# A change to a kernel

A Trainium2 kernel in raw Bass. Each change is traced through the code before it is run; then its result is given, and at the end why.

## The inputs

From the reference program:

~~~python
kernel_name = 'mk_prb_d1_jaxref_r4_78d7f6'
_drawn_inputs = setup_inputs
def setup_inputs(seed: int=0):
    np.random.seed(seed)
    _w = jnp.asarray
    def _L0_attn_setup():
        import jax, jax.numpy as jnp
        import numpy as np
        D_MODEL = 256
        D_STATE = 16
        D_CONV = 4
        EXPAND = 2
        D_INNER = D_MODEL * EXPAND
        B_SZ = 2
        SEQ = 1024
        key = jax.random.key(seed)
        ks = jax.random.split(key, 11)
        rn = lambda i, shape, scale=1.0: jax.random.normal(ks[i], shape, jnp.float32) * scale
        return {'x': rn(0, (B_SZ, SEQ, D_MODEL)), 'W_in': rn(1, (D_MODEL, D_INNER), D_MODEL ** (-0.5)), 'b_in': rn(2, (D_INNER,), 0.01), 'conv_w': rn(3, (D_INNER, 1, D_CONV), 0.1), 'conv_b': rn(4, (D_INNER,), 0.01), 'A': rn(5, (D_STATE, D_STATE), 0.1), 'Bp': rn(6, (D_STATE,)), 'Cp': rn(7, (D_STATE,)), 'Dp': rn(8, (1,)), 'W_out': rn(9, (D_INNER, D_MODEL), D_INNER ** (-0.5)), 'b_out': rn(10, (D_MODEL,), 0.01)}
    _L0_attn_in = _L0_attn_setup()
    def _L0_ffn_setup():
        import jax, jax.numpy as jnp
        import numpy as np
        NUM_HEADS = 16
        TOP_K = 2
        key = jax.random.key(seed)
        ks = jax.random.split(key, 5)
        B, S, D, E = (4, 512, 256, 8)
        scale = 0.02
        return {'x': jax.random.normal(ks[0], (B, S, D), dtype=jnp.float32), 'W_qkv': jax.random.normal(ks[1], (D, 3 * D), dtype=jnp.float32) * scale, 'b_qkv': jnp.zeros((3 * D,), dtype=jnp.float32), 'W_gate': jax.random.normal(ks[2], (D, E), dtype=jnp.float32) * scale, 'b_gate': jnp.zeros((E,), dtype=jnp.float32), 'W_experts': jax.random.normal(ks[3], (E, D, D), dtype=jnp.float32) * scale, 'b_experts': jnp.zeros((E, D), dtype=jnp.float32)}
    _L0_ffn_in = _L0_ffn_setup()
    _d = {'L0_attn_x': _L0_attn_in['x'], 'L0_attn_W_in': _L0_attn_in['W_in'], 'L0_attn_b_in': _L0_attn_in['b_in'], 'L0_attn_conv_w': _L0_attn_in['conv_w'], 'L0_attn_conv_b': _L0_attn_in['conv_b'], 'L0_attn_A': _L0_attn_in['A'], 'L0_attn_Bp': _L0_attn_in['Bp'], 'L0_attn_Cp': _L0_attn_in['Cp'], 'L0_attn_Dp': _L0_attn_in['Dp'], 'L0_attn_W_out': _L0_attn_in['W_out'], 'L0_attn_b_out': _L0_attn_in['b_out'], 'L0_ffn_W_qkv': _L0_ffn_in['W_qkv'], 'L0_ffn_b_qkv': _L0_ffn_in['b_qkv'], 'L0_ffn_W_gate': _L0_ffn_in['W_gate'], 'L0_ffn_b_gate': _L0_ffn_in['b_gate'], 'L0_ffn_W_experts': _L0_ffn_in['W_experts'], 'L0_ffn_b_experts': _L0_ffn_in['b_experts']}
    _x0 = _d['L0_attn_x']
    _d['L0_attn_x'] = jax.random.normal(jax.random.fold_in(jax.random.key(seed), 1), (8, 512, 256), dtype=_x0.dtype)
    del _x0
    return _d
def setup_inputs(seed=0):
    import zlib
    import numpy as np
    out = dict(_drawn_inputs(seed))
    spreads = {'L0_ffn_b_qkv': (0.0, 0.1),
     'L0_ffn_b_gate': (0.0, 0.273),
     'L0_ffn_b_experts': (0.0, 0.361)}
    factors = {'L0_attn_b_in': 8.0, 'L0_attn_b_out': 6.082, 'L0_ffn_W_qkv': 4.433}
    for name, (base, spread) in spreads.items():
        noise = np.random.default_rng([zlib.crc32(name.encode()), seed]).standard_normal(out[name].shape)
        drawn = base * np.exp(spread * noise) if base else spread * noise
        out[name] = jnp.asarray(drawn.astype(out[name].dtype))
    for name, factor in factors.items():
        out[name] = (out[name] * factor).astype(out[name].dtype)
    return out
~~~

## The kernel

This version passes the check below. Parts that the changes do not touch are left out, as marked.

~~~python
from collections import namedtuple
from contextlib import ExitStack
import concourse.bass as bass
from concourse import mybir
F32 = mybir.dt.float32
F32R = mybir.dt.float32r
ALU = mybir.AluOpType
ACT = mybir.ActivationFunctionType
AX = mybir.AxisListType
NB = 8
NG = 4 * NB
# ... lines 12 to 17 stand in the diff
W_E = (W_E0, W_E1, W_E2, W_E3)
Unit = namedtuple("Unit", "kind b i t read bank use frees item before")
COST = {"T": 0.45, "V": 0.75, "Q": 1.42, "Z": 2.05, "Y": 1.42, "C": 0.45, "M": 1.42, "O": 1.5, "B": 0.25, "D": 1.42,
        "X": 0.15, "P": 0.45}
VECTOR = {"T": {1: 0.7}, "V": {1: 0.2}, "Q": {1: 0.8}, "Z": {1: 1.4}, "P": {1: 0.7}, "X": {1: 0.3},
          "Y": {2: 1.1, 3: 1.1, 4: 1.1, 5: 1.1, 6: 0.85}}
WANTED = {("T", i): -30 for i in range(2)}
WANTED.update({("V", i): -30 for i in range(4)})
WANTED.update({("Z", i): -20 for i in range(2)})
WANTED.update({("Q", i): -30 for i in range(4)})
WANTED.update({("Y", i): 4 * i - 8 for i in range(4)})
# ... lines 29 to 39 stand in the diff
    todo = [(k, b, i) for b in range(NB) for k, i in WANTED if b == 0 or k != "B"]
    todo = sorted((u for u in todo if u not in at), key=lambda u: 32 * u[1] + WANTED[u[0], u[2]])
    vector = [1.25 * (0 <= t < STEPS) for t in range(END + 40)]
    def load(kind, b, i, t):
        for k, us in VECTOR.get(kind, {}).items():
            vector[t + k] += us
        if (kind, i) == ("V", 3):
            for k in (3, 4, 5, 6):
                vector[t + k] += 0.6
    def after(key, k):
# ... lines 50 to 56 stand in the diff
            return max(after(("T", b, 1), 1), 32 * b - 10 if i < 2 else 32 * b + 6 if b else 7)
        if kind == "B":
            return 5
        if kind == "Z":
            return max(xh[b] + 5, 4) if b in xh else END
        if kind == "Y":
            t = after(("Z", b, 1), 1) if i == 0 else after(("Y", b, i - 1), 4)
            return max(t, after(("B", 0, 3), 1)) if b == 0 else t
        if kind in "CM":
            return after(("V", b, 3), 8 if kind == "M" else 9)
        return max(after(("Y", b, i // 2 * 2 + 1), 9), after(("C", b, 0), 1))
# ... lines 68 to 74 stand in the diff
        spent = min(spent, 0.0) + max(left / max(last - t, 1), vector[t]) - fixed(t) - sum(COST[u[0]] for u in row)
        for u in row:
            load(*u, t)
        g, rest = divmod(t - 8, 8)
        if rest == 0 and 0 <= g < NG:
            row.append(("X", g // 4, g))
            load(*row[-1], t)
            spent -= COST["X"]
        g, rest = divmod(t - LAG - 9, 8)
        if rest == 0 and 0 <= g < NG:
            row.append(("P", g // 4, g))
            load(*row[-1], t)
            spent -= COST["P"]
        while spent > 0:
# ... lines 89 to 92 left out
            for u in [u, ("Z", u[1], 1)] if u[0] == "Z" else [u]:
                row.append(u)
                at[u] = t
                spent -= COST[u[0]]
# ... lines 97 to 100 left out
            if u[0] == "Y" and u[2] == 3:
                xh[u[1] + 1] = max(ln[u[1] + 1] + 5, t + 1)
                ln[u[1] + 2] = max(32 * u[1] + 64 - 29, xh[u[1] + 1] + 1)
                for k, us in ((0, 1.2), (1, 1.2), (3, 0.85), (4, 0.85)):
                    vector[ln[u[1] + 2] + k] += us
    assert not todo, todo
    for b in range(NB):
        assert max(at["Q", b, 0], at["Q", b, 1]) < 32 * b - 5 + 7 * (b == 0)
        assert max(at["Q", b, 2], at["Q", b, 3]) < 32 * b + 11
        assert b == 0 or at["C", b - 1, 0] < at["V", b, 3] + 6
        assert b < 2 or at["M", b - 2, 15] < at["V", b, 3] + 6
        assert b == 0 or xh[b - 1] + 4 < ln[b] + 5 and at["T", b - 1, 1] < ln[b] + 3
    units, n, item, uses, frees, held = {}, 0, 0, [0] * 3, [0] * 3, [None] * 3
    used, free = [-9] * 3, [-9] * 3
    for t, row in steps.items():
        units[t] = []
        for k, (kind, b, i) in enumerate(row):
# ... lines 118 to 123 left out
            if kind == "Z":
                free[bank] = END if i == 0 else t
                if i == 1:
                    free[units[t][-1].bank] = t
            item += 2 * (kind in "MO")
            held[bank] = u
            units[t].append(u)
# ... lines 131 to 137 stand in the diff
        ("c", "POOL", 5), ("h0", "POOL", 5), ("h1", "POOL", 5), ("l", "DVE", 6)]
ON = {name: on for name, on, _ in GATE}
def gate_at(t, engine):
    for b in range(NB):
        for name, on, late in GATE:
            if on == engine and UNIT["V", b, 3].t + 1 + late == t:
# ... lines 144 to 148 left out
def store_at(b):
    return max(UNIT["P", b, 4 * b + 3].read + 1, UNIT["M", b, 15].read + 2, UNIT["O", b, 3].read + 2)
# ... lines 151 to 155 left out
def program(nc, x, wqk, bqk, wqk0, bqk0, wvg, bv, bg, win, bin_, cw, cwt, cb, A, AT_, Bp, Cp, Dp, wout, bout, wexp, bexp, out):
    ctx = ExitStack()
    with ctx:
        def sb(name, shape, dt=F32):
            return ctx.enter_context(nc.sbuf_tensor(name, shape, dt))
        def sem(name):
            return ctx.enter_context(nc.semaphore(name))
        def F(ap):
            return ap.bitcast(F32)
        PS = [ctx.enter_context(nc.psum_tensor(f"PS{i}", [128, 512], F32)) for i in range(4)]
        OB, FB = PS[0], PS[1:4]
        SB = ctx.enter_context(nc.psum_tensor("SB", [128, 2, 512], F32))
        TB = ctx.enter_context(nc.psum_tensor("TB", [128, 2, 512], F32))
        qst = sb("qst", [128, 3, 2, 512], F32R)
        kst = sb("kst", [128, 3, 2, 512], F32R)
        Pt = sb("Pt", [128, NP, 2, 512])
        uc = sb("uc", [128, 2, 512])
        with ExitStack() as start:
            raw2 = start.enter_context(nc.sbuf_tensor("raw2", [128, 2, 512], F32))
            raw3 = start.enter_context(nc.sbuf_tensor("raw3", [128, 2, 512], F32))
            tiny = start.enter_context(nc.sbuf_tensor("tiny", [128, 4, 512], F32))
            kprow = start.enter_context(nc.sbuf_tensor("kprow", [128, 768], F32))
            halves = start.enter_context(nc.sbuf_tensor("halves", [128, 2, 256], F32R))
            sst = start.enter_context(nc.sbuf_tensor("sst", [128, 512], F32R))
# ... lines 180 to 193 left out
        wouth = sb("wouth", [128, 4, 256], F32R)
        woutl = sb("woutl", [128, 4, 256], F32R)
        weh = sb("weh", [128, 2, 2048], F32R)
        wel = sb("wel", [128, 2, 2048], F32R)
        Rh = sb("Rh", [128, 640], F32R)
        Rl = sb("Rl", [128, 640], F32R)
        Bt = sb("Bt", [128, 4, 512])
        V = sb("V", [128, 2, 4, 16, 17])
        acc = sb("acc", [128, 3, 4, 256])
        xn = sb("xn", [128, 4, 256])
        xh = sb("xh", [128, 1024], F32R)
# ... lines 205 to 224 left out
        at = sb("at", [128, 256])
# ... lines 226 to 233 left out
        sraw = tiny[0:68, 0, :]
        bwr = tiny[0:68, 1, :]
        cbr = tiny[0:68, 2, :]
        binr = tiny[0:68, 3, :]
        bst = halves[0:68, :, :].rearrange("p a c -> p (a c)")
# ... lines 239 to 246 left out
        Rraw = ys[:, :, :].rearrange("p a c -> p (a c)")[:, 0:640]
# ... lines 248 to 253 left out
        s_c = [sem(f"const_in{i}") for i in range(12)]
# ... lines 255 to 259 left out
        s_bt, s_srs = sem("bias_rows_in"), sem("step_rows_in")
# ... lines 261 to 267 left out
        s_ex, s_mh, s_ot = sem("exp_done"), sem("max_hi"), sem("ot_copied")
        s_xTh, s_V, s_qkh, s_zh = sem("xT_hi"), sem("V_copied"), sem("qk_hi"), sem("z_hi")
        s_th, s_yh, s_xh, s_mc = sem("tanh_done"), sem("y_hi"), sem("x_hi"), sem("mt_filled")
        s_pm0, s_Rh, s_bh = sem("decay_done"), sem("R_hi"), sem("b_hi")
        s_dh, s_sh, s_wh = sem("first_stack_hi"), sem("step_rows_hi"), sem("bias_products_hi")
        s_lo = [sem(f"w_lo{i}") for i in range(9)]
        s_init = sem("vector_init")
        s_mx = sem("max_done")
        s_bn, s_ag, s_ve, s_xn = sem("bn_done"), sem("aggr_done"), sem("var_done"), sem("xn_done")
        s_cv, s_y, s_rc = sem("conv_taps"), sem("y_done"), sem("recip_done")
        s_kv, s_kp, s_Rl = sem("krylov_copied"), sem("kernel_row"), sem("R_lo")
        s_bw, s_bl = sem("bias_products"), sem("b_lo")
        s_kz, s_dl, s_sl = sem("krylov_zeroed"), sem("first_stack_lo"), sem("bias_stacks_lo")
# ... lines 281 to 283 left out
        s_xl, s_yl, s_mt, s_ad = sem("x_lo"), sem("y_lo"), sem("mt_added"), sem("att_added")
# ... lines 285 to 287 left out
        stages = [
            (mt[:, :, :].rearrange("p a c -> p (a c)").rearrange("p (k n) -> p k n", k=2), wqk, wqkh[:, :, :], wqkl[:, :, :], 1.0),
            (Pt[:, 1, :, :].rearrange("p a c -> p (a c)")[:, 0:528].rearrange("p (k n) -> p k n", k=2), wvg,
             wvh[:, :, :], wvl[:, :, :], 1.0),
# ... lines 292 to 298 stand in the diff
        ]
        small = [
            (am[:, 0, :], A), (am[:, 1, :], AT_), (V0[0:16, 0:1], Bp.rearrange("(p o) -> p o", o=1)),
# ... lines 302 to 306 left out
        C_A, C_AT, C_BP, C_CP, C_DP, C_BQ, C_BG, C_CW, C_D0, C_CR, C_CC, C_BQ0 = range(12)
        def full(kind, b, i):
            u = UNIT[kind, b, i]
            return s_full[u.bank], u.use
        def freed(kind, b, i):
            u = UNIT[kind, b, i]
# ... lines 313 to 323 left out
        def half_stack(e, g, h, s):
# ... lines 325 to 328 left out
            else:
                e.wait_ge(s_pad, 2 * g + 2)
                e.wait_ge(*full("D", 0, 3))
            src = slice(p, p + 32)
            for w, stack, low in ((0, qst, 2), (1, kst, 1)):
                e.wait_ge(s_qkh, 4 * b + 2 * half + w + 1)
                for k in [n for n in range(3) if n != low] + [low]:
# ... lines 336 to 338 left out
                    e.dma_start(F(stack[dst, r, :, :]), F((qkl if k == low else qkh)[src, w, :])).then_inc(s, 16)
        def shifted_rows(e, k, s):
            p = (0, 64, 8, 72, 16, 80, 24, 88)[k]
            src = kp[p:p + 1, :]
            e.dma_start(Rraw[16 * k:16 * k + 16, :],
                        bass.AP(src.tensor, src.offset + 128 - 16 * k, [[src.ap[0][0], 1], [-1, 16], [1, 640]])).then_inc(s, 16)
        def step_rows(e, p, s):
# ... lines 346 to 351 stand in the diff
            def three(P, pairs, start=True, stop=True):
                n, k, ins = 3 * len(pairs), 0, None
                for (lh, ll), (rh, rl) in pairs:
# ... lines 355 to 358 left out
            def unit(u):
# ... lines 360 to 362 left out
                if u.kind == "X":
                    e.wait_ge(s_mx, 8 * i + 8)
# ... lines 365 to 371 left out
                elif u.kind == "T":
# ... lines 373 to 378 left out
                elif u.kind == "V":
                    if i == 0:
                        e.wait_ge(*freed("T", b, 1))
                        if b == 0:
                            e.wait_ge(s_lo[W_VG], 1)
# ... lines 384 to 386 left out
                elif u.kind == "Q":
                    half, w = divmod(i, 2)
                    if i == 0:
                        e.wait_ge(*freed("T", b, 1))
                        if b == 0:
                            e.wait_ge(s_lo[W_QK], 1)
# ... lines 393 to 395 left out
                elif u.kind == "D":
                    if i == 0:
                        e.wait_ge(*freed("T", 0, 1))
                        e.wait_ge(s_lo[W_Q0], 1)
# ... lines 400 to 402 left out
                elif u.kind == "Z":
                    if i == 0:
                        e.wait_ge(s_xl, 4 * b + 4)
                        if b == 0:
                            e.wait_ge(s_Rl, 1)
# ... lines 408 to 413 left out
                elif u.kind == "Y":
                    if i == 0:
                        e.wait_ge(*freed("Z", b, 1))
                        if b == 0:
                            e.wait_ge(s_lo[W_IN], 1)
# ... lines 419 to 425 left out
                elif u.kind == "M":
                    a, e2 = i % 4, i // 4
                    if b == 0 and a == 0:
                        e.wait_ge(s_lo[W_E[e2]], 1)
# ... lines 430 to 432 left out
                elif u.kind == "O":
                    half, a2 = divmod(i, 2)
                    if a2 == 0:
                        e.wait_ge(s_yl, 4 * b + 2 * half + 2)
                        if half == 0:
                            e.wait_ge(*freed("C", b, 0))
                            if b == 0:
                                e.wait_ge(s_be, 48)
                                e.wait_ge(s_lo[W_OUT], 4)
                    for a in (2 * a2, 2 * a2 + 1):
# ... lines 443 to 446 left out
                        ins = three(o, [((yh[:, 2 * half + k, ts], yl[:, 2 * half + k, ts]),
                                         (wouth[:, 2 * half + k, :], woutl[:, 2 * half + k, :])) for k in range(2)],
                                    start=(half == 1))
                elif u.kind == "B":
                    if i == 0:
                        e.wait_ge(s_sl, 2)
                    ins = e.matmul(P[:, :], bst[:, 128 * i:128 * i + 128], sst[0:68, :], start=True, stop=True)
                ins.then_inc(s_full[u.bank], 1)
            def krylov(s):
                P = TB[:, s % 2, :]
                m = 1 << s
                pw, pt = Pm[:, s % 2, 0:17], Pm[:, s % 2, 17:34]
                if s == 0:
                    e.wait_ge(s_pm0, 2)
                    for c in (C_BP, C_D0, C_CR, C_CC):
                        e.wait_ge(s_c[c], 16)
                else:
                    e.wait_ge(s_kv, 2 * s)
                ins = e.matmul(P[0:17, 0:m], pt, V0[:, 0:m], start=True, stop=True)
                if s < 8:
                    e.matmul(P[0:17, 256:273], pt, pw, start=True, stop=True)
                    ins = e.matmul(P[0:17, 273:290], pw, pt, start=True, stop=True)
                ins.then_inc(s_kx, 1)
            def score(t):
                g, a, jj = t // 8, t % 8 // 2, t % 2
                if t:
                    e.wait_ge(s_mx, t)
                if t in (0, 1):
                    e.wait_ge(*freed("D", 0, 2 * t + 1))
                elif t % 8 == 0:
                    e.wait_ge(*stacked(g))
                for h in range(2):
                    rows = slice(64 * h, 64 * h + 48)
                    ins = e.matmul(SB[:, h, :], qst[rows, g % 3, jj, 128 * a:128 * a + 128], kst[rows, g % 3, jj, :],
                                   start=True, stop=True)
# ... lines 482 to 489 stand in the diff
                if t % 8 == 0:
# ... lines 491 to 497 stand in the diff
                g, a = m // 4, m % 4
                e.wait_ge(s_ex, 2 * m + 2)
                if a == 0:
# ... lines 501 to 507 left out
                for j in range(4):
                    ins = e.matmul(OB[32 * j:32 * j + 17, :], V[:, g // 4 % 2, a, 4 * (g % 4) + j, :],
                                   Pt[:, (2 * m + j % 2) % NP, j // 2, :], start=(a == 0), stop=(a == 3))
                ins.then_inc(s_PV, 1)
            def idle_turns(n):
                for _ in range(n):
# ... lines 514 to 520 stand in the diff
            for t in range(-1, END):
                if 0 <= t < STEPS:
                    score(t)
                if LAG <= t < STEPS + LAG:
                    turned(t - LAG)
                m, odd = divmod(t - LAG - 2, 2)
                if odd == 0 and 0 <= m < STEPS // 2:
                    values(m)
                for u in AT[t]:
                    unit(u)
                    if t == -1:
# ... lines 532 to 537 stand in the diff
                        e.matmul(TB[:, 1, :], ct, V0[:, :], start=True, stop=True).then_inc(s_kr, 1)
                if 0 <= t < 8 and not AT[t]:
                    idle_turns(4)
        @block.scalar
        def _(e):
            def split(w):
                stg, src, hi, lo, sc = stages[w]
                e.wait_ge(s_w[w], 16)
                e.activation(hi, stg, ACT.Copy, scale=sc).then_inc(s_hi[w], 1)
            def mt_copy(item, P, scale=None):
                if item >= NM:
                    e.wait_ge(s_mt, item - NM + 1)
                elif item == 0:
                    e.wait_ge(s_lo[W_QK], 1)
                if scale is None:
                    return e.copy(mt[:, item % NM, :], P)
                return e.activation(mt[:, item % NM, :], P, ACT.Copy, scale=scale)
            def unit(u):
# ... lines 556 to 559 left out
                if u.kind == "X":
                    if i:
                        e.wait_ge(*max_rows(i - 1))
                    e.copy(mh[:, :], P[0:16, 0:128]).then_inc(s_mh, 1)
                elif u.kind == "T":
                    if b == 1 and i == 0:
                        e.wait_ge(s_lo[W_E2], 1)
                        e.wait_ge(s_lo[W_E3], 1)
                    e.copy(xTh[b % 2][:, i, :], P[:, :]).then_inc(s_xTh, 1)
                elif u.kind == "V":
                    if b >= 2 and i == 0:
                        e.wait_ge(s_PV, 16 * (b - 1))
                    e.copy(V[:, b % 2, i, :, 0:16], P[:, 0:256].rearrange("p (h d) -> p h d", h=16)).then_inc(s_V, 1)
                elif u.kind == "Q":
                    half, w = divmod(i, 2)
                    g = 4 * b + 2 * half
                    if w == 0:
                        if g:
                            e.wait_ge(*stacked(g - 1))
                        else:
                            e.wait_ge(s_c[C_BQ], 16)
                    m = 2 * w + half
                    e.activation(qkh[:, w, :], P[:, :], ACT.Identity, bias=bq[:, m:m + 1]).then_inc(s_qkh, 1)
                elif u.kind == "D":
                    jj, w = divmod(i, 2)
                    if i == 0:
                        e.wait_ge(s_c[C_BQ0], 16)
                    if w == 0:
                        e.activation(qst[:, 0, jj, :], P[:, :], ACT.Identity, bias=bq0[:, jj:jj + 1]).then_inc(s_dh, 2)
                    else:
                        e.wait_ge(s_pad, 2)
                        for h in range(2):
                            r = slice(64 * h, 64 * h + 48)
                            e.activation(kst[r, 0, jj, :], P[r, :], ACT.Identity,
                                         bias=bq0[r, 2 + jj:3 + jj]).then_inc(s_dh, 1)
                elif u.kind == "Z":
                    e.wait_ge(*full("Z", b, 0))
                    for f in range(2):
                        e.copy(zh[:, f, :], FB[UNIT["Z", b, f].bank][:, :]).then_inc(s_zh, 1)
                elif u.kind == "Y":
# ... lines 600 to 607 stand in the diff
                        e.wait_ge(*full("O", b - 1, 1))
                    e.copy(cT[:, :], P[0:72, :]).then_inc(s_free[u.bank], 1)
                elif u.kind == "M":
# ... lines 611 to 619 left out
                elif u.kind == "B":
                    if i == 0:
                        e.wait_ge(s_lo[W_E0], 1)
                        e.wait_ge(s_lo[W_E1], 1)
                    e.copy(Bt[:, i, :], P[:, :]).then_inc(s_free[u.bank], 1)
            def tanh(b, d):
# ... lines 626 to 631 left out
                e.activation(th[:, :], ys[:, d % 2, :], ACT.Tanh, scale=0.5).then_inc(s_th, 1)
            def y_hi(b, d):
# ... lines 634 to 638 left out
                e.copy(yh[:, d, :], th[:, :]).then_inc(s_yh, 1)
            def x_hi(b, a):
# ... lines 641 to 643 left out
                e.copy(xhn[:, a, :], xn[:, a, :]).then_inc(s_xh, 1)
            def krylov(s):
                P = TB[:, s % 2, :]
                m = 1 << s
                e.wait_ge(s_kx, s + 1)
                if s < 8:
                    e.copy(Pm[:, (s + 1) % 2, :], P[0:17, 256:290]).then_inc(s_kv, 1)
                e.copy(V0[:, m:2 * m], P[0:17, 0:m]).then_inc(s_kv, 1)
            def at_start(t):
# ... lines 653 to 683 stand in the diff
            e.wait_ge(s_c[C_AT], 16)
            for k in range(2):
                e.activation(Pm[0:16, 0, 17 * k:17 * k + 16], am[:, k, :], ACT.Tanh).then_inc(s_pm0, 1)
            for s in range(2):
                krylov(s)
            split(W_Q0)
# ... lines 690 to 697 stand in the diff
                    if T >= NP:
# ... lines 699 to 705 stand in the diff
                    if g:
                        e.wait_ge(*full("P", (g - 1) // 4, g - 1))
                    else:
                        e.wait_ge(s_kr, 1)
                    e.copy(ot[:, :], OB[:, :]).then_inc(s_ot, 1)
                for u in late(t):
                    unit(u)
                    if t == -1:
                        for s in KRYLOV.get((u.kind, u.i), ()):
                            krylov(s)
# ... lines 716 to 721 stand in the diff
                        e.copy(kp[:, 256:768], TB[:, 1, :]).then_inc(s_kp, 1)
                        e.wait_ge(s_kp, 1)
                        e.wait_ge(s_c[C_DP], 16)
# ... lines 725 to 734 left out
                for b, name in gate_at(t, "ACT"):
                    e.wait_ge(*gate_done(b, "s"))
                    e.activation(G[:, 1, :, :], G[:, 0, :, :], ACT.Exp).then_inc(s_gate["ACT"], 1)
                at_start(t)
        @block.vector
        def _(e):
            def split(w):
                stg, src, hi, lo, sc = stages[w]
                e.wait_ge(s_hi[w], 1)
                if w == W_OUT:
                    for a in range(4):
                        e.scalar_tensor_tensor(out=lo[:, a, :], in0=stg[:, a, :], scalar=sc, in1=F(hi)[:, a, :],
                                               op0=ALU.mult, op1=ALU.subtract).then_inc(s_lo[w], 1)
                else:
                    e.tensor_tensor(lo, stg, F(hi), ALU.subtract).then_inc(s_lo[w], 1)
            def conv(b, d, s):
                y, v, n = ys[:, d % 2, :], uc[:, d % 2, :], 4 * b + d
                if s == 0:
# ... lines 753 to 755 left out
                    else:
                        e.wait_ge(s_Rl, 1)
                        if n == 0:
                            e.wait_ge(s_c[C_CW], 16)
# ... lines 760 to 768 left out
            def unit(u):
                P, b, i = FB[u.bank], u.b, u.i
                if u.kind == "X":
                    e.wait_ge(s_mh, i + 1)
                    ins = e.tensor_tensor(ml[:, :], P[0:16, 0:128], F(mh[:, :]), ALU.subtract)
                elif u.kind == "P":
                    return normalise(i)
                elif u.kind == "T":
                    e.wait_ge(s_xTh, 2 * b + i + 1)
                    ins = e.tensor_tensor(xTl[b % 2][:, i, :], P[:, :], F(xTh[b % 2][:, i, :]), ALU.subtract)
                elif u.kind == "V":
                    e.wait_ge(s_V, 4 * b + i + 1)
                    if i == 0:
                        if b:
                            e.wait_ge(*gate_done(b - 1, "c"))
                        else:
                            e.wait_ge(s_c[C_BG], 16)
                    ins = e.tensor_tensor(G[:, 0, i, :], P[:, 256:264], bgb[:, :], ALU.add)
                elif u.kind == "Q":
                    half, w = divmod(i, 2)
                    m = 2 * w + half
                    e.wait_ge(s_qkh, 4 * b + i + 1)
                    ins = e.scalar_tensor_tensor(out=qkl[:, w, :], in0=P[:, :], scalar=bq[:, m:m + 1],
                                                 in1=F(qkh[:, w, :]), op0=ALU.add, op1=ALU.subtract)
                elif u.kind == "Z" and i == 1:
                    for f in range(2):
                        v = UNIT["Z", b, f]
                        e.wait_ge(s_zh, 2 * b + f + 1)
                        e.tensor_tensor(zl[:, f, :], FB[v.bank][:, :], F(zh[:, f, :]),
                                        ALU.subtract).then_inc(s_free[v.bank], 1)
                    return
                elif u.kind == "D":
                    jj, w = divmod(i, 2)
                    stack = (qst, kst)[w]
                    for h in range(2):
                        r = slice(64 * h + 32 - 32 * w, 64 * h + 48 - 32 * w)
                        e.wait_ge(s_dh, 2 * i + 2 if w == 0 else 2 * i + h + 1)
                        ins = e.scalar_tensor_tensor(out=stack[r, 0, jj, :], in0=P[r, :],
                                                     scalar=bq0[r, 2 * w + jj:2 * w + jj + 1],
                                                     in1=F(stack[r, 0, jj, :]), op0=ALU.add, op1=ALU.subtract)
                        if h == 0:
                            ins.then_inc(s_dl, 1)
                else:
                    return
                ins.then_inc(s_free[u.bank], 1)
            def normalise(g):
# ... lines 815 to 823 left out
                e.tensor_tensor(at[:, :].rearrange("p (a c) -> p a c", c=16), O4[:, :, 0:16],
                                rc[:, :].unsqueeze(2).to_broadcast([128, 16, 16]),
                                ALU.mult).then_inc(s_free[u.bank], 1)
            def gate(b, name):
                def bc(v):
                    return v.unsqueeze(2).to_broadcast([128, 4, 8])
                def after(*names):
                    for k in names:
                        e.wait_ge(*gate_done(b, k))
                src = 2 if name in ("x0", "q0") else 0
                if name == "m":
                    for a in range(4):
                        e.wait_ge(*freed("V", b, a))
# ... lines 837 to 846 left out
                elif name[0] == "q":
                    after("x" + name[1])
                    ins = e.tensor_tensor(G[:, 3, :, :], G[:, src, :, :], bc(g4[:, 3, :]), ALU.is_ge)
                elif name[0] == "y":
                    after("w" + name[1])
                    ins = e.tensor_reduce(g4[:, 4, :], G[:, 3, :, :], AX.X, ALU.max)
                elif name[0] == "k":
                    after("y" + name[1])
                    ins = e.tensor_tensor(G[:, 4 + int(name[1]), :, :], G[:, 3, :, :], bc(g4[:, 4, :]), ALU.is_equal)
                elif name == "d":
                    after("k0")
                    ins = e.scalar_tensor_tensor(out=G[:, 0, :, :], in0=G[:, 4, :, :], scalar=-2.0, in1=G[:, 2, :, :],
                                                 op0=ALU.mult, op1=ALU.add)
                else:
                    after("h0", "h1")
                    if b == 0:
                        e.wait_ge(s_init, 4)
                    ins = e.tensor_tensor(cst[:, :, 20:28], cpad[:, b % 2, :, :], F(cst[:, :, 0:8]), ALU.subtract)
                ins.then_inc(s_gate["DVE"], 1)
            def layer_norm(b, k):
                if 0 <= k < 4:
# ... lines 868 to 872 left out
                    e.bn_stats(st6[:, k, :], acc[:, b % 3, k, :]).then_inc(s_bn, 1)
                    e.wait_ge(s_bn, 4 * b + k + 1)
                    e.bn_aggr(mv[:, k, :], st6[:, k, :]).then_inc(s_ag, 1)
                if k == 3:
                    e.wait_ge(s_ag, 4 * b + 4)
                    e.tensor_scalar(ve[:, :], mv[:, :, 1], 1e-5, None, ALU.add).then_inc(s_ve, 1)
                if 5 <= k < 9:
                    a = k - 5
                    if a == 0:
                        e.wait_ge(s_rs, b + 1)
                        if b:
                            e.wait_ge(s_xl, 4 * b)
                            e.wait_ge(*full("T", b - 1, 1))
# ... lines 886 to 912 stand in the diff
                e.wait_ge(s_S, t + 1)
                if t % 8 == 0 and g >= 2:
                    e.wait_ge(*full("X", (g - 2) // 4, g - 2))
                e.tensor_reduce(mx[:, g % 2, 0:2, 4 * jj + a], SB[:, :, :], AX.X, ALU.max).then_inc(s_mx, 1)
            e.memset(Pm[:, 0, :], 0.0).then_inc(s_kz, 1)
            e.memset(V0[:, 0:1], 0.0).then_inc(s_kz, 1)
            e.wait_ge(s_kz, 1)
            for c in (16, 33):
                e.memset(Pm[:, 0, c:c + 1], 1.0).then_inc(s_kz, 1)
            e.wait_ge(s_kz, 3)
            e.memset(Pm[0:16, 0, 16:17], 0.0).then_inc(s_kz, 1)
            e.memset(OB[:, :], 0.0).then_inc(s_init, 1)
            e.memset(F(cst[:, :, :]), 0.0).then_inc(s_init, 1)
            e.memset(F(be[:, :]), 0.0).then_inc(s_init, 1)
            e.wait_ge(s_init, 2)
            e.memset(F(cst[:, :, 0:28]), 1.0).then_inc(s_init, 1)
            e.memset(mx[:, :, :, :], 0.0).then_inc(s_init, 1)
            for k in range(9):
# ... lines 931 to 943 stand in the diff
                        split(W_VG)
                for b, d in y_read(t - 5):
                    e.wait_ge(s_th, 4 * b + d + 1)
                    e.scalar_tensor_tensor(out=th[:, :], in0=th[:, :], scalar=1.0, in1=ys[:, d % 2, :], op0=ALU.add,
                                           op1=ALU.mult).then_inc(s_y, 1)
# ... lines 949 to 959 left out
        def _(e):
            last = {}
            def acc_settled(b, a):
                if (b, a) in last:
                    e.wait_ge(*last[b, a])
                else:
                    e.wait_ge(s_xn, 4 * b + a + 1)
            def grow(item, b, a):
                e.wait_ge(s_mc, item + 1)
                acc_settled(b, a)
                v = acc[:, b % 3, a, :]
                e.tensor_tensor(v, v, mt[:, item % NM, :], ALU.add).then_inc(s_mt, 1)
                last[b, a] = s_mt, item + 1
            def add_attention(g):
                b, c = g // 4, 64 * (g % 4)
                v = acc[:, b % 3, :, c:c + 64]
# ... lines 976 to 978 left out
                e.tensor_tensor(v, v, at[:, :].rearrange("p (a c) -> p a c", a=4), ALU.add).then_inc(s_ad, 1)
                for a in range(4):
                    last[b, a] = s_ad, g + 1
            def gate(b, name):
# ... lines 983 to 1000 left out
                elif name == "c":
                    e.wait_ge(*gate_done(b, "t"))
                    if b >= 2:
                        e.wait_ge(s_mc, UNIT["M", b - 2, 15].item + 2)
# ... lines 1005 to 1013 left out
            def split(w):
                stg, src, hi, lo, sc = stages[w]
                e.wait_ge(s_hi[w], 1)
                e.tensor_tensor(lo, stg, F(hi), ALU.subtract).then_inc(s_lo[w], 1)
            def unit(u):
                if u.kind in "MO":
                    for k in range(2):
                        grow(u.item + k, u.b, u.i % 4 if u.kind == "M" else 2 * (u.i % 2) + k)
                elif u.kind == "P":
                    add_attention(u.i)
# ... lines 1024 to 1032 left out
            for h in range(2):
                e.memset(F(kst[64 * h + 32:64 * h + 64, 0, :, :]), -1.0).then_inc(s_pad, 1)
# ... lines 1035 to 1042 left out
            e.wait_ge(s_c[C_CP], 16)
            e.tensor_copy(ct[0:16, :], cpc[:, 0:1].to_broadcast([16, 128])).then_inc(s_ct, 1)
            e.wait_ge(s_xn, 4)
            for r in (1, 2):
                for h in range(2):
                    e.memset(F(kst[64 * h + 32:64 * h + 64, r, :, :]), -1.0).then_inc(s_pad, 1)
                    e.wait_ge(s_pad, 2 * r + h + 1)
            for k in range(8):
# ... lines 1051 to 1056 stand in the diff
            for t in range(-1, END + 1):
                for b in range(NB):
                    a = t - XH[b] - 1
                    if 0 <= a < 4:
                        e.wait_ge(s_xh, 4 * b + a + 1)
                        e.tensor_tensor(xln[:, a, :], xn[:, a, :], F(xhn[:, a, :]), ALU.subtract).then_inc(s_xl, 1)
                for u in early(t) + late(t):
                    unit(u)
                for b, name in gate_at(t, "POOL"):
                    gate(b, name)
                for b in range(1, NB):
                    if t == LN[b] + 2:
# ... lines 1069 to 1076 stand in the diff
                        e.wait_ge(*full("B", 0, 3))
                        e.wait_ge(s_be, 48)
                    e.tensor_tensor(yl[:, d, :], th[:, :], F(yh[:, d, :]), ALU.subtract).then_inc(s_yl, 1)
        @block.sync
        def _(e):
            def load_const(c):
                e.dma_start(*small[c]).then_inc(s_c[c], 16)
            def load_w(w):
                e.dma_start(stages[w][0], kp_rows(stages[w][1])).then_inc(s_w[w], 16)
            def load_x(b):
                e.dma_start(acc[:, b % 3, :, :], x[b].rearrange("(a p) d -> p a d", p=128)).then_inc(s_x[b % 3], 16)
# ... lines 1088 to 1090 left out
            def max_row(g):
                e.wait_ge(*freed("X", g // 4, g))
                for h in range(2):
                    for k, m in enumerate((mh, ml)):
                        row = slice(64 * h + 48 + k, 64 * h + 49 + k)
                        e.dma_start(F(qst[row, g % 3, :, :]), F(m[8 * h:8 * h + 8, :])).then_inc(s_mr[g % 3], 16)
            def store(b):
                e.wait_ge(s_ad, 4 * b + 4)
                e.wait_ge(s_mt, max(UNIT["O", b, 3].item, UNIT["M", b, 15].item) + 2)
                e.dma_start(out[b].rearrange("(a p) d -> p a d", p=128), acc[:, b % 3, :, :]).then_inc(s_out, 16)
            for a in range(4):
                e.dma_start(acc[:, 0, a, :], x[0, 128 * a:128 * a + 128, :]).then_inc(s_x0[a], 16)
# ... lines 1103 to 1105 left out
            load_w(W_E0)
            load_w(W_E1)
            e.wait_ge(s_tz, 1)
            for p in (0, 32, 64):
                e.dma_start(bwr[p:p + 4, :], cwt).then_inc(s_bt, 16)
                e.dma_start(cbr[p + 3:p + 4, :], cb).then_inc(s_bt, 16)
                e.dma_start(binr[p:p + 4, :], bin_).then_inc(s_bt, 16)
            for part, src in ((slice(96, 104), bexp), (slice(104, 105), bout), (slice(105, 106), bv)):
                e.dma_start(tiny[part, 2, 0:256], src).then_inc(s_br, 16)
            load_x(1)
            for w in (W_IN, W_E2, W_OUT, W_E3):
                load_w(w)
            e.wait_ge(s_kp, 3)
            for k in range(4):
                shifted_rows(e, k, s_rr[0])
# ... lines 1121 to 1131 stand in the diff
                    for part, src in ((slice(0, 10), bhi), (slice(10, 20), blo), (slice(20, 28), bhi[0:8, :])):
                        e.dma_start(F(be[part, :]), F(src)).then_inc(s_be, 16)
                g, rest = divmod(t - 8, 8)
                if rest == 0 and 0 <= g < NG:
                    max_row(g)
                for b in range(NB):
                    if t == store_at(b):
                        store(b)
                        if b + 3 < NB:
                            e.wait_ge(s_out, 16 * b + 16)
                            load_x(b + 3)
            e.wait_ge(s_out, 16 * NB)
def kernel(**inputs):
# ... lines 1145 to 1153 left out
    lay = {
        "x": t["L0_attn_x"],
        "wqk": heads(wqkv[:, 0:512]),
        "bqk": heads(bqkv[0:512]).reshape(4, 128).T,
# ... lines 1158 to 1167 left out
        "cwt": t["L0_attn_conv_w"].T,
# ... lines 1169 to 1189 left out
~~~

## The check

Each version is built for the chip and then run in the instruction-level simulator with its race detector on. The run must end, and the outputs must be finite and agree with the reference within bounds. A version can fail by a data race, a semaphore race, a deadlock, NaN or inf, wrong values, a read of memory that it has not written, or a refusal by the build. The simulator fills memory that was never written with NaN and refuses most reads of bytes that still belong to an earlier tile.

## Change 1, to the kernel above

~~~diff
--- before.py
+++ after.py
@@ -12,6 +12,7 @@
 STEPS = 8 * NG
 LAG = 11
 END = STEPS + LAG + 5
+FREE = STEPS - LAG + 1
 NP = 3
 NM = 4
 W_QK, W_VG, W_E0, W_E1, W_IN, W_OUT, W_E2, W_E3, W_Q0 = range(9)
@@ -29,11 +30,11 @@
 WANTED.update({("M", i): 2 * i for i in range(16)})
 WANTED.update({("O", i): i // 2 * 8 + 6 + i % 2 * 2 for i in range(4)})
 WANTED.update({("C", 0): -12, ("B", 0): -10, ("B", 1): -10, ("B", 2): -10, ("B", 3): -10})
-FIRST = {-1: [("T", 0), ("T", 1), ("D", 0), ("D", 1), ("D", 2), ("D", 3), ("V", 0)], 0: [("V", 1), ("V", 2), ("V", 3)],
+FIRST = {-1: [("T", 0), ("T", 1), ("D", 0), ("D", 1), ("D", 2), ("D", 3)], 0: [("V", 0), ("V", 1), ("V", 2), ("V", 3)],
          1: [("Q", 0), ("Q", 1)]}
 def plan():
     steps = {t: [] for t in range(-2, END + 1)}
-    at, xh, ln = {}, {0: -1}, {0: -1, 1: 2}
+    at, xh, ln = {}, {0: -1}, {0: -1, 1: 5}
     for t, row in FIRST.items():
         steps[t] = [(k, 0, i) for k, i in row]
         at.update({u: t for u in steps[t]})
@@ -50,7 +51,7 @@
         return at[key] + k if key in at else END
     def soonest(kind, b, i):
         if kind == "T":
-            return max([ln.get(b, END) + 5, 7] + [after(("M", b - 2, n), 1) for n in range(16) if b >= 2])
+            return max([ln.get(b, END) + 5, 9] + [after(("M", b - 2, n), 1) for n in range(16) if b >= 2])
         if kind == "V":
             return max(after(("T", b, 1), 1), 32 * b - 18 if b > 1 else 0)
         if kind == "Q":
@@ -68,7 +69,7 @@
     def fixed(t):
         pairs = (0 <= t < STEPS) + (LAG <= t < STEPS + LAG)
         return 0.45 * pairs + 1.05 * (LAG + 2 <= t < STEPS + LAG + 2 and (t - LAG) % 2 == 0)
-    last, spent = STEPS + LAG - 3, 0.0
+    last, spent = STEPS + LAG - 1, 0.0
     for t in range(END):
         row = steps[t]
         left = sum(COST[u[0]] for u in todo) + sum(fixed(n) + (COST["X"] + COST["P"]) / 8 for n in range(t, last))
@@ -131,7 +132,7 @@
     return units, xh, ln
 AT, XH, LN = plan()
 UNIT = {(u.kind, u.b, u.i): u for units in AT.values() for u in units}
-KRYLOV = {("T", 1): (2, 3), ("D", 0): (4,), ("D", 1): (5,), ("D", 2): (6,), ("D", 3): (7,), ("V", 0): (8,)}
+KRYLOV = {("T", 1): (2, 3), ("D", 0): (4,), ("D", 1): (5,), ("D", 2): (6,), ("D", 3): (7,)}
 GATE = [("m", "DVE", 0), ("s", "POOL", 0), ("e", "ACT", 1), ("z", "DVE", 2), ("r", "DVE", 2), ("g", "POOL", 2),
         ("x0", "DVE", 3), ("q0", "DVE", 3), ("w0", "POOL", 3), ("y0", "DVE", 4), ("k0", "DVE", 4), ("d", "DVE", 4),
         ("x1", "DVE", 4), ("q1", "DVE", 4), ("w1", "POOL", 4), ("y1", "DVE", 5), ("k1", "DVE", 5), ("t", "POOL", 5),
@@ -292,7 +293,7 @@
             (Bt[:, 0:2, :], wexp[:, 0:512], weh[:, :, 0:512], wel[:, :, 0:512], 1.0),
             (Bt[:, 2:4, :], wexp[:, 512:1024], weh[:, :, 512:1024], wel[:, :, 512:1024], 1.0),
             (Pt[:, 2, :, :], win, winh[:, :, :], winl[:, :, :], 1.0),
-            (uc[:, :, :].rearrange("p a c -> p (a c)").rearrange("p (k n) -> p k n", k=4), wout, wouth[:, :, :], woutl[:, :, :], 0.5),
+            (acc[:, 2, :, :], wout, wouth[:, :, :], woutl[:, :, :], 0.5),
             (raw2[:, :, :], wexp[:, 1024:1536], weh[:, :, 1024:1536], wel[:, :, 1024:1536], 1.0),
             (raw3[:, :, :], wexp[:, 1536:2048], weh[:, :, 1536:2048], wel[:, :, 1536:2048], 1.0),
             (Pt[:, 0, :, :], wqk0, wq0h, wq0l, 1.0),
@@ -346,6 +347,8 @@
             src = kp[32:33, :]
             e.dma_start(sraw[p:p + 4, :],
                         bass.AP(src.tensor, src.offset + 253, [[src.ap[0][0], 1], [1, 4], [1, 512]])).then_inc(s, 16)
+        def turned_bank(t):
+            return SB if t >= FREE and (t - FREE) % 2 == 0 else TB
         block = ctx.enter_context(nc.Block())
         @block.tensor
         def _(e):
@@ -482,8 +485,10 @@
                 ins.then_inc(s_S, 1)
             def turned(t):
                 g, a, jj = t // 8, t % 8 // 2, t % 2
-                if t:
-                    e.wait_ge(s_ex, t)
+                if t == FREE:
+                    e.wait_ge(s_mx, STEPS)
+                elif t:
+                    e.wait_ge(s_ex, t - (t > FREE))
                 else:
                     e.wait_ge(s_kp, 1)
                     e.wait_ge(s_pad, 2)
@@ -491,7 +496,7 @@
                     e.wait_ge(*max_rows(g))
                 for h in range(2):
                     rows = slice(64 * h, 64 * h + 50)
-                    ins = e.matmul(TB[:, h, :], kst[rows, g % 3, jj, 128 * a:128 * a + 128], qst[rows, g % 3, jj, :],
+                    ins = e.matmul(turned_bank(t)[:, h, :], kst[rows, g % 3, jj, 128 * a:128 * a + 128], qst[rows, g % 3, jj, :],
                                    start=True, stop=True)
                 ins.then_inc(s_ST, 1)
             def values(m):
@@ -514,7 +519,7 @@
                     e.matmul(OB[:, 0:128], ident[:, :], ident[:, :], start=True, stop=True)
             e.wait_ge(s_id, 2)
             e.wait_ge(s_init, 1)
-            idle_turns(10)
+            idle_turns(16)
             for s in range(2):
                 krylov(s)
                 idle_turns(2)
@@ -532,6 +537,8 @@
                         for s in KRYLOV.get((u.kind, u.i), ()):
                             krylov(s)
                             idle_turns(3 * (u.kind == "T"))
+                    if t == 0 and (u.kind, u.i) == ("V", 0):
+                        krylov(8)
                     if t == 0 and (u.kind, u.i) == ("V", 1):
                         e.wait_ge(s_kv, 17)
                         e.wait_ge(s_ct, 4)
@@ -600,8 +607,6 @@
                     n = 4 * b + i
                     if n >= 2:
                         e.wait_ge(s_cv, 4 * n - 4)
-                    else:
-                        e.wait_ge(s_lo[W_OUT], 4)
                     e.copy(uc[:, i % 2, :], P[:, :]).then_inc(s_free[u.bank], 1)
                 elif u.kind == "C":
                     if b:
@@ -653,31 +658,33 @@
                 if t == 0:
                     split(W_E0)
                 elif t == 1:
+                    e.wait_ge(s_bw, 2)
+                    e.copy(bst, bwr).then_inc(s_wh, 1)
                     split(W_E1)
                 elif t == 2:
-                    e.wait_ge(s_bw, 2)
-                    e.copy(bst, bwr).then_inc(s_wh, 1)
-                    split(W_E2)
-                elif t == 3:
                     e.wait_ge(s_rr[0], 64)
                     e.wait_ge(s_rr[1], 64)
                     e.copy(Rh[:, :], Rraw).then_inc(s_Rh, 1)
                     e.wait_ge(s_srs, 48)
                     e.copy(sst[0:68, :], sraw).then_inc(s_sh, 1)
+                elif t == 3:
+                    split(W_IN)
                 elif t == 4:
-                    split(W_IN)
+                    split(W_E2)
                 elif t == 5:
                     split(W_E3)
-                elif t == 6:
-                    split(W_OUT)
                 elif t == 8:
                     e.wait_ge(s_br, 48)
                     e.copy(bhi, braw).then_inc(s_bh, 1)
+                elif t == 12:
+                    split(W_OUT)
             for i in (C_A, C_AT):
                 e.dma_start(*small[i]).then_inc(s_c[i], 16)
+            e.wait_ge(s_kz, 5)
+            for i in (C_BP, C_CR):
+                e.dma_start(*small[i]).then_inc(s_c[i], 16)
             e.dma_start(stages[W_Q0][0], kp_rows(wqk0)).then_inc(s_w[W_Q0], 16)
-            e.wait_ge(s_kz, 5)
-            for i in (C_BP, C_CR, C_CC, C_D0, C_CP, C_DP):
+            for i in (C_CC, C_D0, C_CP, C_DP):
                 e.dma_start(*small[i]).then_inc(s_c[i], 16)
             e.dma_start(stages[W_VG][0], kp_rows(wvg)).then_inc(s_w[W_VG], 16)
             e.wait_ge(s_c[C_A], 16)
@@ -690,8 +697,8 @@
             for t in range(-1, END + 1):
                 for u in early(t):
                     unit(u)
-                    if t == 0:
-                        krylov(8)
+                    for s in KRYLOV.get((u.kind, u.i), ()) if t == 0 else ():
+                        krylov(s)
                 T = t - LAG
                 if 0 <= T < STEPS:
                     e.wait_ge(s_ST, T + 1)
@@ -699,7 +706,7 @@
                         e.wait_ge(s_PV, (T - NP) // 2 + 1)
                     else:
                         e.wait_ge(s_lo[(W_Q0, W_VG, W_IN)[T]], 1)
-                    e.activation(Pt[:, T % NP, :, :], TB[:, :, :], ACT.Exp, scale=0.25).then_inc(s_ex, 1)
+                    e.activation(Pt[:, T % NP, :, :], turned_bank(T)[:, :, :], ACT.Exp, scale=0.25).then_inc(s_ex, 1)
                 g, rest = divmod(t - LAG - 8, 8)
                 if rest == 0 and 0 <= g < NG:
                     e.wait_ge(s_PV, 4 * g + 4)
@@ -716,6 +723,8 @@
                         if (u.kind, u.i) == ("T", 1):
                             split(W_VG)
                             split(W_QK)
+                    if t == 0 and (u.kind, u.i) == ("V", 0):
+                        krylov(8)
                     if t == 0 and (u.kind, u.i) == ("V", 1):
                         e.wait_ge(s_kr, 1)
                         e.wait_ge(s_id, 3)
@@ -886,27 +895,19 @@
                     e.tensor_scalar(xn[:, a, :], acc[:, b % 3, a, :], mv[:, a, 0:1], rs[:, a:a + 1], ALU.subtract,
                                     ALU.mult).then_inc(s_xn, 1)
             def at_start(t):
-                if t == 0:
-                    split(W_E0)
-                elif t == 1:
-                    e.wait_ge(s_bt, 144)
-                    e.tensor_tensor(bwr, bwr, binr, ALU.mult).then_inc(s_bw, 1)
-                    e.wait_ge(s_bw, 1)
-                    e.tensor_tensor(bwr, bwr, cbr, ALU.add).then_inc(s_bw, 1)
-                elif t == 2:
+                if t == 2:
+                    e.wait_ge(s_Rh, 1)
+                    e.tensor_tensor(Rl[:, :], Rraw, F(Rh[:, :]), ALU.subtract).then_inc(s_Rl, 1)
+                elif t == 3:
+                    split(W_IN)
                     e.wait_ge(s_wh, 1)
                     e.tensor_tensor(bst[64:68, :], bwr[64:68, :], F(bst[64:68, :]), ALU.subtract).then_inc(s_sl, 1)
-                elif t == 3:
-                    e.wait_ge(s_Rh, 1)
-                    e.tensor_tensor(Rl[:, :], Rraw, F(Rh[:, :]), ALU.subtract).then_inc(s_Rl, 1)
                     e.wait_ge(s_sh, 1)
                     e.tensor_tensor(sst[32:36, :], sraw[32:36, :], F(sst[32:36, :]), ALU.subtract).then_inc(s_sl, 1)
-                elif t == 4:
-                    split(W_IN)
                 elif t == 8:
                     e.wait_ge(s_bh, 1)
                     e.tensor_tensor(blo, braw, F(bhi), ALU.subtract).then_inc(s_bl, 1)
-                elif t == 6:
+                elif t == 13:
                     split(W_OUT)
             def largest(t):
                 g, a, jj = t // 8, t % 8 // 2, t % 2
@@ -931,13 +932,16 @@
                 layer_norm(0, k)
             split(W_Q0)
             for t in range(-1, END + 1):
+                if t == 0:
+                    unit(UNIT["D", 0, 3])
                 if 0 <= t < STEPS:
                     largest(t)
                 for s in (3, 2, 1, 0):
                     for b, d in y_read(t - s - 1):
                         conv(b, d, s)
                 for u in early(t):
-                    unit(u)
+                    if u.kind != "D":
+                        unit(u)
                 for u in late(t):
                     unit(u)
                     if t == -1 and (u.kind, u.i) == ("T", 1):
@@ -1051,6 +1055,10 @@
                 e.memset(wr[:, k:k + 1], float(8 - k)).then_inc(s_wr, 1)
             e.memset(V[:, :, :, :, 16:17], 1.0).then_inc(s_pc, 1)
             split(W_QK)
+            e.wait_ge(s_bt, 144)
+            e.tensor_tensor(bwr, bwr, binr, ALU.mult).then_inc(s_bw, 1)
+            e.wait_ge(s_bw, 1)
+            e.tensor_tensor(bwr, bwr, cbr, ALU.add).then_inc(s_bw, 1)
             e.wait_ge(s_kp, 3)
             for k in range(4, 8):
                 shifted_rows(e, k, s_rr[1])
@@ -1069,8 +1077,14 @@
                         e.wait_ge(s_ve, b + 1)
                         e.wait_ge(s_xn, 4 * b)
                         e.tensor_tensor(rs[:, :], ve[:, :], mhalf[:, :], ALU.pow).then_inc(s_rs, 1)
-                if t in (1, 3, 5):
-                    split(W_E[t // 2 + 1])
+                if t == 1:
+                    split(W_E0)
+                elif t == 2:
+                    split(W_E1)
+                elif t == 4:
+                    split(W_E2)
+                elif t == 5:
+                    split(W_E3)
                 for b, d in y_read(t - 6):
                     e.wait_ge(s_yh, 4 * b + d + 1)
                     if b == 0 and d < 2:
@@ -1121,11 +1135,13 @@
             for p in (0, 32, 64):
                 step_rows(e, p, s_srs)
             stack(1)
-            load_x(2)
             for t in range(0, END + 2):
                 g, rest = divmod(t + 5, 8)
                 if rest == 0 and 2 <= g < NG:
                     stack(g)
+                if t == 16:
+                    e.wait_ge(s_lo[W_OUT], 4)
+                    load_x(2)
                 if t == 10:
                     e.wait_ge(s_bl, 1)
                     e.wait_ge(s_init, 3)
~~~

### Trace

1. Hunks in order.
 - `FREE = 246`.
 - `FIRST` moves V0 to step 0, and `ln[1]` goes from 2 to 5.
 - T's floor is 9 and `last` is 266.
 - `KRYLOV` loses V0.
 - W_OUT's staging moves from `uc` to `acc[:, 2]`.
 - `turned_bank` selects SB or TB.
 - `turned` has new waits on s_mx and s_ex.
 - `idle_turns(16)` replaces 10.
 - PE and ACT run `krylov(8)` after V0 at t=0.
 - Y on ACT loses its s_lo[W_OUT] wait.
 - ACT splits and constant DMAs are reordered, and so is DVE `at_start`.
 - DVE reads D3 before `largest(0)`.
 - POOL takes the bwr products and all four W_E splits.
 - SP's `load_x(2)` moves to t=16.

2. Tail banks. `turned(246)` is issued at step 257, after the last `score(255)`. It writes SB. Does anything still read SB? `e.wait_ge(s_mx, STEPS)` asks for 256, and `largest(255)` makes the 256th increment. Both halves of SB are therefore read out.

3. It drops the s_ex wait, but `turned(245)` used TB, so TB is untouched. `turned(247)` writes TB and waits s_ex ≥ 246. exp(245), the last TB reader, gives 246. `turned(248)` writes SB and waits 247, which exp(246) gives. `turned(255)` waits 254 and writes TB, last read by exp(253), which gives 254. Each wait is exact.

4. ACT reads `turned_bank(T)` after `s_ST >= T + 1`, with the same function and argument as the writer. The Pt slot is still guarded by `s_PV`. When PE writes one pair of banks while ACT reads the other, the banks differ, so no PSUM collision arises (the Trainium skill's "PSUM — Partial Sum Buffer" makes the bank and quadrant the unit).

5. Krylov chain. On PE at t=-1, T1 gives s=2,3, D0 gives 4, D1 gives 5, D2 gives 6 and D3 gives 7. At t=0 V0 is followed by krylov(8), which waits s_kv ≥ 16. ACT krylov 0..7 gives 2 each, 16 in total. ACT must run krylov(7) before PE gets past this wait.

6. The definition of `early` is left out. The old `if t == 0: krylov(8)` inside `for u in early(t)` could run only once, so early(0) held one unit, the old last one, V0. The row now ends at D3. ACT thus runs D3 and krylov(7) in early(0) through the conditional loop, which parses as `(KRYLOV.get(...) if t == 0 else ())`. Then late(0) gives V0 and krylov(8), and s_kv reaches 17. PE waits 17 only after V1. There is no cycle: krylov(8) on ACT needs s_kx 9, posted by PE right after V0.

7. TB during this: krylov(8) writes TB[:,0], last read by ACT krylov(6), covered by 16. `TB[:, 1, :]` for the kernel row comes after 17, so krylov(7)'s read is over. Its `pt` lies in Pm slot 0, which krylov(7) wrote.

8. DVE D3: `unit(UNIT["D", 0, 3])` at t=0, then `if u.kind != "D"` skips it in early(0). Is it done twice or never? If D3 is the single early unit, exactly once. Its waits are s_dh 7 and 8: D0, D1 and D2 give 6, and D3's two activations give 7 and 8. `score(1)` waits freed D3, while `score(0)` waits only freed D1 from late(-1). `largest(0)` after D3 therefore holds nobody up.

9. V0 at step 0: PE waits freed T1 and s_lo[W_VG]. The split follows T1 in late(-1) on DVE, and ACT's half is there too. Closed by program order.

10. bwr on POOL: waits s_bt 144, which is three passes of three DMAs at 16. The multiply increments s_bw to 1, that is awaited, and the add gives 2. Those DMAs wait only s_tz on SP; its increment is left out. ACT t=1 waits s_bw 2 and copies bst. POOL does this ahead of its own s_kp wait, so it does not need ACT's later steps. DVE at t=3 reads bwr after s_wh, itself behind s_bw 2. The operands are SBUF fp32, legal on POOL.

11. Rh and Rl: ACT t=2 waits s_rr[0] and s_rr[1] 64, each of four DMAs behind s_kp 3, which comes at ACT t=0. DVE t=2 waits s_Rh. DVE t=3 waits s_hi[W_IN] (ACT t=3), s_wh (t=1) and s_sh (t=2). s_sl still reaches 2, as B needs.

12. W_E splits: ACT t=0,1,4,5 against POOL t=1,2,4,5, each behind s_hi. Every set is split exactly once; the removed DVE `split(W_E0)` is now POOL's at t=1. B on ACT waits s_lo of E0 and E1 before overwriting Bt. T of b=1 waits E2 and E3. Both are set at POOL steps that do not depend on ACT's T copy of b=1. The E3 split needs ACT t=5. If `at_start(5)` stands after a B copy in step 5, that copy waits only for E0 and E1, done at POOL step 2.

13. W_OUT staging: `acc[:, 2, :, :]` is [128,4,256], the shape of `wouth`, and `stg[:, a, :]` stays valid. The load is the first write there, since `load_x(2)` now comes at t=16 behind s_lo[W_OUT] ≥ 4, the four DVE increments of t=13. DVE's reads follow s_hi from ACT t=12, so both readers are ordered before the DMA. `ln[2]` is at least 35, so x(2) is wanted much later.

14. Could SP's wait at t=16 lock? DVE step 13 needs ACT step 12, which needs `max_row(0)` (SP t=8) and `stack(2)` at most (SP t=11). Both are issued earlier. `max_row(1)` comes after the wait, and nothing at DVE step 13 needs it. O of b=0 cannot precede Y1 + 9, with Y1 at least 4 after Y0 and Y0 after step 4, so PE meets W_OUT near step 18 or later.

15. Y's removed wait protected `uc` as staging; `uc` no longer stages anything. For n of 0 and 1 there is no earlier user among the printed lines.

16. ACT's constant DMAs: s_kz reaches 5 (2+2+1) on DVE with no ACT dependence. All six small loads remain, and W_Q0 is still loaded before its split.

17. Layer norm of b=1 at t=5: POOL's rs at t=7 waits s_ve from DVE t=6. DVE up to 8 needs nothing of POOL past step 7 in the printed lines. The schedule's assertions with `last = 266` and the new floors cannot be replayed, since the choice lines are left out. The buffers that reuse the start scratch are also partly unseen.

18. Weighing: the riskiest new access is PE's write of SB at `turned(246)`, closed by `e.wait_ge(s_mx, STEPS)`; next is the W_OUT staging, closed by `e.wait_ge(s_lo[W_OUT], 4)`. No printed line yields a fault. What remains is the unseen planner and scratch aliases. The forecast is a pass.

Verdict before the run: it passes the check (chance of passing: 82 in 100).

### Result

The version passed the check. It also gave the right result on a Trainium2 chip.

## Why change 1 passed

A near version failed with a data race:

~~~text
RaceCondition: Serialization hazard (Pool instruction with Q7 core 4 reading SBUF partitions 64-79 then Pool instruction with Q7 core 0 reading SBUF partitions 64-79): the earlier instruction is Pool instruction #42 and engine Pool is only synchronized with Pool instructions through #33 when the current instruction issues; two Q7 cores both reading, or both writing, the same 16 SBUF partitions at the same time can corrupt data and hang the Pool engine (seen on trn2 hardware). Make the Pool engine wait for the earlier instruction's completion before it issues the current one.
Earlier instruction:
[cut]
~~~

From that version to this one:

~~~diff
--- before.py
+++ after.py
@@ -901,4 +901,8 @@
                 elif t == 3:
                     split(W_IN)
+                    e.wait_ge(s_wh, 1)
+                    e.tensor_tensor(bst[64:68, :], bwr[64:68, :], F(bst[64:68, :]), ALU.subtract).then_inc(s_sl, 1)
+                    e.wait_ge(s_sh, 1)
+                    e.tensor_tensor(sst[32:36, :], sraw[32:36, :], F(sst[32:36, :]), ALU.subtract).then_inc(s_sl, 1)
                 elif t == 8:
                     e.wait_ge(s_bh, 1)
@@ -1077,10 +1081,5 @@
                     split(W_E0)
                 elif t == 2:
-                    e.wait_ge(s_wh, 1)
-                    e.tensor_tensor(bst[64:68, :], bwr[64:68, :], F(bst[64:68, :]), ALU.subtract).then_inc(s_sl, 1)
                     split(W_E1)
-                elif t == 3:
-                    e.wait_ge(s_sh, 1)
-                    e.tensor_tensor(sst[32:36, :], sraw[32:36, :], F(sst[32:36, :]), ALU.subtract).then_inc(s_sl, 1)
                 elif t == 4:
                     split(W_E2)
~~~

The place most easily broken is the pair of small split subtractions on partition slices. This version issues `bst[64:68, :]` and `sst[32:36, :]` on DVE at step 3, behind `s_wh` and `s_sh`.

The near version issued them on Pool at steps 2 and 3. The message gives the rule. In a Pool compute instruction the Q7 cores count from the operand's start partition, and two cores must not both read the same 16 partitions unless Pool first waits for the earlier instruction. With start 64, core 0 reads 64-79, which fits `bst[64:68, :]`. With start 0, core 4 reads them.

The cut message does not name the earlier instruction. Two printed Pool instructions that start at partition 0 stand shortly before it: `split(W_E0)` from step 1, and after it the `xln[:, a, :]` subtraction of step 2 (`a` is 2, since `XH[0]` is -1), which is issued last. Pool's `e.wait_ge(s_wh, 1)` covers the `bwr` products through `s_bw`, but neither of these: their `s_lo` and `s_xl` increments are not awaited there, and Pool was synchronized only through #33 while the earlier instruction was #42.

Moving the pair to DVE removes the Pool reads with starts 64 and 32. The splits and `bwr` products left on Pool start at partition 0, so they keep one core map. `s_sl` still reaches 2.

The hazard is real on trn2 per the message. The near version on a chip: not run.

The trace in hindsight. The reasons cover most new risks: step 3's s_ex counts, step 5's 16 and step 6's 17 for s_kv, step 13's staging behind `e.wait_ge(s_lo[W_OUT], 4)`, and step 14's step 18 for O all recount.

The core hazard was not examined. Step 10 checked the Pool products for legality and waits but not for start partition, and step 11 followed the two subtractions on DVE without asking why the engine matters.

Step 6 inferred the content of early(0), step 15 rested on printed lines only, and step 17 named DVE's step for s_ve although the `layer_norm` call is left out. The pass settles for the simulator the planner's assertions and the scratch aliases that step 17 left open; the chip gave the right result too.

To carry over. When a change moves compute to Pool, compare each operand's start partition with the Pool instructions still in flight: different starts over the same 16 partitions need a wait on the earlier one's completion.
